# Start-up reordering: GPSIMD constant set-up, the `constants` thresholds that consumers wait for, and early DMA issue on the scalar and sync queues

A Trainium2 kernel in raw Bass, reviewed for correctness before it was run.

## The reference

~~~python
import numpy as np
import jax
import jax.numpy as jnp
def _softmax(x, axis=-1):
    return jax.nn.softmax(x, axis=axis)
def _gelu(x):
    return jax.nn.gelu(x, approximate=True)
def _silu(x):
    return jax.nn.silu(x)
def _sigmoid(x):
    return jax.nn.sigmoid(x)
def _layernorm(x, axis=-1, eps=1e-05):
    m = jnp.mean(x, axis=axis, keepdims=True)
    v = jnp.var(x, axis=axis, keepdims=True)
    return (x - m) / jnp.sqrt(v + eps)
def _scatter_add(tgt, idx, src, axis=0):
    return tgt.at[idx].add(src)
def _segment_sum(src, seg, n):
    return jax.ops.segment_sum(src, seg, n)
kernel_name = 'mk_cond_seq_d4_seqx_r8_6e42ae'
def setup_inputs(seed: int=0):
    np.random.seed(seed)
    _w = jnp.asarray
    def _rec_inputs():
        import jax
        import jax.numpy as jnp
        _rk = jax.random.key(seed)
        x = -1.528e-05 + 0.9999 * jax.random.normal(jax.random.fold_in(_rk, 1), (32, 32, 256), jnp.float32)
        _lenS = 32 - jax.random.randint(jax.random.fold_in(_rk, 7), (32,), 0, max(1, 32 // 4) + 1, jnp.int32)
        _lenS2 = 32 - jax.random.randint(jax.random.fold_in(_rk, 8), (32,), 0, max(1, 32 // 4) + 1, jnp.int32)
        itok_B_1_2 = jax.random.randint(jax.random.fold_in(_rk, 11), (32,), 1, 3, jnp.int32)
        itok_B_17_1546 = jax.random.randint(jax.random.fold_in(_rk, 13), (32,), 17, 1547, jnp.int32)
        return (x, itok_B_1_2, itok_B_17_1546, _lenS)
    x, itok_B_1_2, itok_B_17_1546, _lenS = _rec_inputs()
    def _L0_cond_setup():
        import jax, jax.numpy as jnp
        import numpy as np
        H = 256
        K = 128
        R = 3
        B = 8
        S = 256
        LN_EPS = 1e-05
        key = jax.random.key(seed)
        ks = jax.random.split(key, 8)
        sd_d = 1.0 / np.sqrt(H)
        sd_u = 1.0 / np.sqrt(K)
        return {'role': jax.random.randint(ks[0], (B,), 0, R), 'hidden_states': jax.random.normal(ks[1], (B, S, H), dtype=jnp.float32), 'W_down': jax.random.uniform(ks[2], (R, H, K), jnp.float32, -sd_d, sd_d), 'b_down': jax.random.uniform(ks[3], (R, K), jnp.float32, -sd_d, sd_d), 'W_up': jax.random.uniform(ks[4], (R, K, H), jnp.float32, -sd_u, sd_u), 'b_up': jax.random.uniform(ks[5], (R, H), jnp.float32, -sd_u, sd_u), 'gamma': jnp.ones((R, H), jnp.float32), 'beta': jnp.zeros((R, H), jnp.float32)}
    _L0_cond_all = _L0_cond_setup()
    _L0_cond_in = {k: v for k, v in _L0_cond_all.items() if k in ('W_down', 'b_down', 'W_up', 'b_up', 'gamma', 'beta')}
    del _L0_cond_all
    def _L1_cond_setup():
        import jax, jax.numpy as jnp
        import numpy as np
        B, T, V = (8, 64, 256)
        H = 4 * V
        key = jax.random.key(seed)
        ks = jax.random.split(key, 16)
        s = lambda n: 1.0 / np.sqrt(n)
        inp = {'x': jax.random.uniform(ks[0], (B, T, V), dtype=jnp.float32), 'lens': jax.random.randint(ks[1], (B,), 1, T, dtype=jnp.int64), 'target_codes': jax.random.randint(ks[2], (B,), 0, V, dtype=jnp.int64), 'Wq': jax.random.normal(ks[3], (V, V), jnp.float32) * s(V), 'Wk': jax.random.normal(ks[4], (V, V), jnp.float32) * s(V), 'Wv': jax.random.normal(ks[5], (V, V), jnp.float32) * s(V), 'Wp': jax.random.normal(ks[6], (V, V), jnp.float32) * s(V), 'bp': jnp.zeros((V,), jnp.float32), 'cW1': jax.random.normal(ks[7], (V, H), jnp.float32) * s(V), 'cb1': jnp.zeros((H,), jnp.float32), 'cW2': jax.random.normal(ks[8], (H, V), jnp.float32) * s(H), 'cb2': jnp.zeros((V,), jnp.float32), 'mW1': jax.random.normal(ks[9], (2 * V, H), jnp.float32) * s(2 * V), 'mb1': jnp.zeros((H,), jnp.float32), 'mW2': jax.random.normal(ks[10], (H, V), jnp.float32) * s(H), 'mb2': jnp.zeros((V,), jnp.float32)}
        return inp
    _L1_cond_all = _L1_cond_setup()
    _L1_cond_in = {k: v for k, v in _L1_cond_all.items() if k in ('Wq', 'Wk', 'Wv', 'Wp', 'bp', 'cW1', 'cb1', 'cW2', 'cb2', 'mW1', 'mb1', 'mW2', 'mb2')}
    del _L1_cond_all
    def _L2_cond_setup():
        import jax, jax.numpy as jnp
        import numpy as np
        H = 256
        K = 128
        R = 3
        B = 8
        S = 256
        LN_EPS = 1e-05
        key = jax.random.key(seed)
        ks = jax.random.split(key, 8)
        sd_d = 1.0 / np.sqrt(H)
        sd_u = 1.0 / np.sqrt(K)
        return {'role': jax.random.randint(ks[0], (B,), 0, R), 'hidden_states': jax.random.normal(ks[1], (B, S, H), dtype=jnp.float32), 'W_down': jax.random.uniform(ks[2], (R, H, K), jnp.float32, -sd_d, sd_d), 'b_down': jax.random.uniform(ks[3], (R, K), jnp.float32, -sd_d, sd_d), 'W_up': jax.random.uniform(ks[4], (R, K, H), jnp.float32, -sd_u, sd_u), 'b_up': jax.random.uniform(ks[5], (R, H), jnp.float32, -sd_u, sd_u), 'gamma': jnp.ones((R, H), jnp.float32), 'beta': jnp.zeros((R, H), jnp.float32)}
    _L2_cond_all = _L2_cond_setup()
    _L2_cond_in = {k: v for k, v in _L2_cond_all.items() if k in ('W_down', 'b_down', 'W_up', 'b_up', 'gamma', 'beta')}
    del _L2_cond_all
    def _L3_cond_setup():
        import jax, jax.numpy as jnp
        import numpy as np
        B, S, H = (8, 256, 256)
        BN = 128
        E = 3
        LN_EPS = 1e-05
        key = jax.random.key(seed)
        ks = jax.random.split(key, 8)
        stream = jax.random.randint(ks[0], (B,), 0, E, dtype=jnp.int32)
        hidden_states = jax.random.normal(ks[1], (B, S, H), dtype=jnp.float32)
        W_down = jax.random.normal(ks[2], (E, H, BN), dtype=jnp.float32) * 0.02
        b_down = jnp.zeros((E, BN), dtype=jnp.float32)
        W_up = jax.random.normal(ks[3], (E, BN, H), dtype=jnp.float32) * 0.02
        b_up = jnp.zeros((E, H), dtype=jnp.float32)
        ln_w = jnp.ones((E, H), dtype=jnp.float32)
        ln_b = jnp.zeros((E, H), dtype=jnp.float32)
        return {'stream': stream, 'hidden_states': hidden_states, 'W_down': W_down, 'b_down': b_down, 'W_up': W_up, 'b_up': b_up, 'ln_w': ln_w, 'ln_b': ln_b}
    _L3_cond_all = _L3_cond_setup()
    _L3_cond_in = {k: v for k, v in _L3_cond_all.items() if k in ('W_down', 'b_down', 'W_up', 'b_up', 'ln_w', 'ln_b')}
    del _L3_cond_all
    return {'x': x, 'itok_B_1_2': itok_B_1_2, 'itok_B_17_1546': itok_B_17_1546, '_lenS': _lenS, 'L0_cond_W_down': _L0_cond_in['W_down'], 'L0_cond_b_down': _L0_cond_in['b_down'], 'L0_cond_W_up': _L0_cond_in['W_up'], 'L0_cond_b_up': _L0_cond_in['b_up'], 'L0_cond_gamma': _L0_cond_in['gamma'], 'L0_cond_beta': _L0_cond_in['beta'], 'L1_cond_Wq': _L1_cond_in['Wq'], 'L1_cond_Wk': _L1_cond_in['Wk'], 'L1_cond_Wv': _L1_cond_in['Wv'], 'L1_cond_Wp': _L1_cond_in['Wp'], 'L1_cond_bp': _L1_cond_in['bp'], 'L1_cond_cW1': _L1_cond_in['cW1'], 'L1_cond_cb1': _L1_cond_in['cb1'], 'L1_cond_cW2': _L1_cond_in['cW2'], 'L1_cond_cb2': _L1_cond_in['cb2'], 'L1_cond_mW1': _L1_cond_in['mW1'], 'L1_cond_mb1': _L1_cond_in['mb1'], 'L1_cond_mW2': _L1_cond_in['mW2'], 'L1_cond_mb2': _L1_cond_in['mb2'], 'L2_cond_W_down': _L2_cond_in['W_down'], 'L2_cond_b_down': _L2_cond_in['b_down'], 'L2_cond_W_up': _L2_cond_in['W_up'], 'L2_cond_b_up': _L2_cond_in['b_up'], 'L2_cond_gamma': _L2_cond_in['gamma'], 'L2_cond_beta': _L2_cond_in['beta'], 'L3_cond_W_down': _L3_cond_in['W_down'], 'L3_cond_b_down': _L3_cond_in['b_down'], 'L3_cond_W_up': _L3_cond_in['W_up'], 'L3_cond_b_up': _L3_cond_in['b_up'], 'L3_cond_ln_w': _L3_cond_in['ln_w'], 'L3_cond_ln_b': _L3_cond_in['ln_b']}
def reference(x, itok_B_1_2, itok_B_17_1546, _lenS, L0_cond_W_down, L0_cond_b_down, L0_cond_W_up, L0_cond_b_up, L0_cond_gamma, L0_cond_beta, L1_cond_Wq, L1_cond_Wk, L1_cond_Wv, L1_cond_Wp, L1_cond_bp, L1_cond_cW1, L1_cond_cb1, L1_cond_cW2, L1_cond_cb2, L1_cond_mW1, L1_cond_mb1, L1_cond_mW2, L1_cond_mb2, L2_cond_W_down, L2_cond_b_down, L2_cond_W_up, L2_cond_b_up, L2_cond_gamma, L2_cond_beta, L3_cond_W_down, L3_cond_b_down, L3_cond_W_up, L3_cond_b_up, L3_cond_ln_w, L3_cond_ln_b):
    import jax
    import jax.numpy as jnp
    def _L0_cond_ref(role, hidden_states, W_down, b_down, W_up, b_up, gamma, beta):
        import jax, jax.numpy as jnp
        import numpy as np
        H = 256
        K = 128
        R = 3
        B = 8
        S = 256
        LN_EPS = 1e-05
        h = jnp.einsum('bsh,bhk->bsk', hidden_states, W_down[role]) + b_down[role][:, None, :]
        h = jax.nn.gelu(h, approximate=False)
        u = jnp.einsum('bsk,bkh->bsh', h, W_up[role]) + b_up[role][:, None, :]
        y = hidden_states + u
        mean = jnp.mean(y, axis=-1, keepdims=True)
        var = jnp.mean(jnp.square(y - mean), axis=-1, keepdims=True)
        yn = (y - mean) * jax.lax.rsqrt(var + LN_EPS)
        return yn * gamma[role][:, None, :] + beta[role][:, None, :]
    def _L1_cond_ref(x, lens, target_codes, Wq, Wk, Wv, Wp, bp, cW1, cb1, cW2, cb2, mW1, mb1, mW2, mb2):
        import jax, jax.numpy as jnp
        import numpy as np
        B, T, V = (8, 64, 256)
        H = 4 * V
        scale = V ** (-0.5)
        q = x @ Wq
        k = x @ Wk
        v = x @ Wv
        attn = jnp.einsum('btd,bTd->btT', q, k) * scale
        attn = jax.nn.softmax(attn, axis=-1)
        attn_out = jnp.einsum('btT,bTd->btd', attn, v) @ Wp + bp
        target_embed = jax.nn.one_hot(target_codes, V, dtype=x.dtype)[:, None, :]
        cms_out = jax.nn.gelu(attn_out @ cW1 + cb1, approximate=False) @ cW2 + cb2
        cms_out = cms_out + target_embed
        concat = jnp.concatenate([attn_out, cms_out], axis=-1)
        modifier = jax.nn.gelu(concat @ mW1 + mb1, approximate=False) @ mW2 + mb2
        out = jnp.clip(x + cms_out + modifier, 0.0, 1.0)
        return out
    def _L2_cond_ref(role, hidden_states, W_down, b_down, W_up, b_up, gamma, beta):
        import jax, jax.numpy as jnp
        import numpy as np
        H = 256
        K = 128
        R = 3
        B = 8
        S = 256
        LN_EPS = 1e-05
        h = jnp.einsum('bsh,bhk->bsk', hidden_states, W_down[role]) + b_down[role][:, None, :]
        h = jax.nn.gelu(h, approximate=False)
        u = jnp.einsum('bsk,bkh->bsh', h, W_up[role]) + b_up[role][:, None, :]
        y = hidden_states + u
        mean = jnp.mean(y, axis=-1, keepdims=True)
        var = jnp.mean(jnp.square(y - mean), axis=-1, keepdims=True)
        yn = (y - mean) * jax.lax.rsqrt(var + LN_EPS)
        return yn * gamma[role][:, None, :] + beta[role][:, None, :]
    def _L3_cond_ref(stream, hidden_states, W_down, b_down, W_up, b_up, ln_w, ln_b):
        import jax, jax.numpy as jnp
        import numpy as np
        B, S, H = (8, 256, 256)
        BN = 128
        E = 3
        LN_EPS = 1e-05
        Wd = W_down[stream]
        bd = b_down[stream]
        Wu = W_up[stream]
        bu = b_up[stream]
        g = ln_w[stream]
        b = ln_b[stream]
        residual = hidden_states
        h = jnp.einsum('bsh,bhk->bsk', hidden_states, Wd) + bd[:, None, :]
        h = jax.nn.gelu(h, approximate=False)
        h = jnp.einsum('bsk,bkh->bsh', h, Wu) + bu[:, None, :]
        h = residual + h
        mean = jnp.mean(h, axis=-1, keepdims=True)
        var = jnp.mean(jnp.square(h - mean), axis=-1, keepdims=True)
        h = (h - mean) * jax.lax.rsqrt(var + LN_EPS)
        return h * g[:, None, :] + b[:, None, :]
    x = _L0_cond_ref(itok_B_1_2, x, L0_cond_W_down, L0_cond_b_down, L0_cond_W_up, L0_cond_b_up, L0_cond_gamma, L0_cond_beta)
    x = _L1_cond_ref(x, _lenS, itok_B_17_1546, L1_cond_Wq, L1_cond_Wk, L1_cond_Wv, L1_cond_Wp, L1_cond_bp, L1_cond_cW1, L1_cond_cb1, L1_cond_cW2, L1_cond_cb2, L1_cond_mW1, L1_cond_mb1, L1_cond_mW2, L1_cond_mb2)
    x = _L2_cond_ref(itok_B_1_2, x, L2_cond_W_down, L2_cond_b_down, L2_cond_W_up, L2_cond_b_up, L2_cond_gamma, L2_cond_beta)
    x = _L3_cond_ref(itok_B_1_2, x, L3_cond_W_down, L3_cond_b_down, L3_cond_W_up, L3_cond_b_up, L3_cond_ln_w, L3_cond_ln_b)
    return x
_drawn_inputs = setup_inputs
def setup_inputs(seed=0):
    import zlib
    import numpy as np
    out = dict(_drawn_inputs(seed))
    spreads = {'L0_cond_gamma': (1.0, 0.2),
     'L0_cond_beta': (0.0, 0.1),
     'L1_cond_bp': (0.0, 0.1),
     'L1_cond_cb1': (0.0, 0.1),
     'L1_cond_cb2': (0.0, 0.1),
     'L1_cond_mb1': (0.0, 0.1),
     'L1_cond_mb2': (0.0, 0.1),
     'L2_cond_gamma': (1.0, 0.2),
     'L2_cond_beta': (0.0, 0.1),
     'L3_cond_b_down': (0.0, 0.68),
     'L3_cond_b_up': (0.0, 0.1),
     'L3_cond_ln_w': (1.0, 0.2),
     'L3_cond_ln_b': (0.0, 0.1)}
    factors = {'L0_cond_b_down': 3.024}
    for name, (base, spread) in spreads.items():
        noise = np.random.default_rng([zlib.crc32(name.encode()), seed]).standard_normal(out[name].shape)
        drawn = base * np.exp(spread * noise) if base else spread * noise
        out[name] = jnp.asarray(drawn.astype(out[name].dtype))
    for name, factor in factors.items():
        out[name] = (out[name] * factor).astype(out[name].dtype)
    return out
~~~

## The kernel before

This version passed the check below.

Parts that the change does not touch are left out, as marked.

~~~python
from contextlib import ExitStack
import concourse.bass as bass
from concourse import mybir
F32 = mybir.dt.float32
F32R = mybir.dt.float32r
I32 = mybir.dt.int32
U32 = mybir.dt.uint32
ALU = mybir.AluOpType
ACT = mybir.ActivationFunctionType
X_AXIS = mybir.AxisListType.X
P = 128
B, S, D = 32, 32, 256
N = B * S
R = 3
KD = D // P
HID = 4 * D
JT = HID // P
HALF = N // 2
G = HALF // P
WB = P // S
WIN = N // P
MESSY = (4, 5)
FULL = WIN - len(MESSY)
PASSES = FULL + 2 * len(MESSY)
ORDER = {0: (0, 1, 2, 3, 6, 7, 4, 5), 2: tuple(range(WIN)), 3: tuple(range(WIN))}
HALF_FULL = 4
LN_EPS = 1e-5
SCALE = float(D) ** -0.5
BD, GAMMA0, BETA0, GAMMA2, BETA2 = (0, 1, 2), 3, 5, 7, 9
PER_ROLE = 11
BP = PER_ROLE * R
CB1, CB2 = BP + KD, BP + KD + JT
MB1, MB2 = CB2 + KD, CB2 + KD + JT
ROWS = MB2 + KD
XSLOTS, YSLOTS, WSLOTS, TSLOTS = 3, 4, 4, 8
LOAD_BANKS = (2, 2, 1, 2, 1, 2, 1, 2)
PROJECT_BANKS, SCORE_BANKS = (0, 4), (2, 7)
PHASES = ((0, HALF), (HALF, HALF), (0, HALF), (HALF, HALF // 2), (HALF + HALF // 2, HALF // 2))
STAGE = 3
# ... lines 40 to 116 left out
def build(nc, a, out):
    steps = plan()
    with ExitStack() as ctx:
# ... lines 120 to 129 left out
        def sem(name):
            return ctx.enter_context(nc.semaphore(name))
        bank = [ctx.enter_context(nc.psum_tensor(f"bank{b}", [P, 512], F32)) for b in range(8)]
# ... lines 133 to 411 left out
        def _(sp):
            sp.dma_start(roles_i[:, :], a["itok_B_1_2"].partition_broadcast(P)).then_inc(ids_in, 16)
            sp.dma_start(role_col_i[:, 0:1], a["itok_B_1_2"].rearrange("(b o) -> b o", o=1)).then_inc(ids_in, 16)
            sp.dma_start(role_col_i[:, 1:2], a["itok_B_17_1546"].rearrange("(b o) -> b o", o=1)).then_inc(ids_in, 16)
            for n, pair in enumerate((("L1_cond_Wq", "L1_cond_Wk"), ("L1_cond_Wv", "L1_cond_Wp"))):
                for m, w in enumerate(pair):
                    sp.dma_start(tiled(n)[:, KD * m:KD * (m + 1), :],
                                 a[w].rearrange("(k p) n -> p k n", p=P)).then_inc(stage_in[n], 16)
            def piece(p):
                slot, _ = filling(p)
                src, view, _ = pieces[p]
                if p == 1:
                    sp.wait_ge(wT_ps, 2)
                elif p == 2:
                    sp.wait_ge(fold_ps, KD)
                elif p > 2:
                    sp.wait_ge(w_ready, p - STAGE + 1)
                sp.dma_start(view(slot), src).then_inc(stage_in[slot], 16)
            role = {}
            def load_role(column):
                role[column] = sp.value_load(chunk_role_i[0:1, column:column + 1], min_val=0, max_val=R - 1)
            def adapter_weights(layer, n):
                c, column = passes_of(layer)[n]
                if layer == 3:
                    slot, down, up, done = n % WSLOTS, wdB, wuB, wB_in
                    if n >= WSLOTS:
                        sp.wait_ge(upB_ps, place_of(3, passes_of(3)[n - WSLOTS][0]) + 1)
                else:
                    i = n + (PASSES if layer else 0)
                    slot, down, up, done = i % WSLOTS, wdA, wuA, wA_in
                    if i >= WSLOTS:
                        user, m = (0, i - WSLOTS) if i - WSLOTS < PASSES else (2, i - WSLOTS - PASSES)
                        sp.wait_ge(upA_ps, lane_a(user, passes_of(user)[m][0]) + 1)
                r = role[column]
                sp.dma_start(down[slot][:, :, :],
                             a[down_w[layer]].rearrange("r (k p) n -> r p k n", p=P)[bass.ds(r, 1), :, :, :]
                             .rearrange("r p k n -> (r p) k n")).then_inc(done[slot], 16)
                sp.dma_start(up[slot][:, :],
                             a[up_w[layer]][bass.ds(r, 1), :, :].rearrange("r p n -> (r p) n")).then_inc(done[slot], 16)
            sp.wait_ge(constants, 1)
            for m, w in enumerate(("L0_cond_b_up", "L2_cond_b_up", "L3_cond_b_up")):
                sp.dma_start(bu_rows[0:2 * R, m, :],
                             a[w].unsqueeze(0).to_broadcast([2, R, D])).then_inc(bu_late_in if m else bu_in, 16)
            sp.wait_ge(chunks_ready, 1)
            for n in range(PASSES):
                if n == FULL:
                    sp.wait_ge(rest_roles_ready, 1)
                load_role(passes_of(0)[n][1])
                adapter_weights(0, n)
                if n in (4, 7):
                    piece((4, 7).index(n))
            for name, w in (("gamma3", "L3_cond_ln_w"), ("beta3", "L3_cond_ln_b")):
                sp.dma_start(table[name][:, :, :], a[w].partition_broadcast(P)).then_inc(tables_in, 16)
            piece(2)
            piece(3)
            for n in range(WSLOTS):
                adapter_weights(2, n)
                adapter_weights(3, n)
            for p in range(4, len(pieces)):
                piece(p)
            for n in range(WSLOTS, PASSES):
                adapter_weights(2, n)
                adapter_weights(3, n)
        @block.tensor
        def _(pe):
            read = [None] * 8
            def take(b, done, value):
                if read[b]:
                    pe.wait_ge(*read[b])
                read[b] = (done, value)
            def split_matmul(dst, w, x, first, last):
                pe.matmul(dst, w[0], x[0], start=first, stop=False)
                pe.matmul(dst, w[0], x[1], start=False, stop=False)
                return pe.matmul(dst, w[1], x[0], start=False, stop=last)
            def vectors():
                pe.wait_ge(constants, 1)
                pe.wait_ge(vectors_in, (3 + 4 * KD) * 16)
                pe.wait_ge(mlp_vectors_in, 5 * 16)
                take(0, vectors_ready, 1)
                pe.transpose(bank[0][:, 0:ROWS], vec_rows[:, :], ident[0:ROWS, 0:ROWS]).then_inc(vectors_ps, 1)
            def find_order():
                pe.wait_ge(sorts_ready, 1)
                take(1, rows_in_ready, 1)
                pe.matmul(bank[1][:, 0:FULL], seat[:, :], rows_of[:, :], start=True, stop=True).then_inc(order_ps, 1)
            def rest():
                pe.wait_ge(rest_sorts_ready, 1)
                pe.wait_ge(spread_ready, 1)
                take(0, rest_ready, 1)
                pe.matmul(bank[0][:, 0:4], seat2[:, :], rest_values[:, :], start=True, stop=True)
                pe.matmul(bank[0][:, 8:8 + 2 * WB], spread[:, 0, :], sorts[:, 16:24],
                          start=True, stop=True).then_inc(rest_ps, 1)
            def chunk_vectors():
                pe.wait_ge(role_hot_ready, 1)
                pe.wait_ge(vectors_in, (3 + 4 * KD) * 16)
                take(5, chunk_vecs_ready, 1)
                pe.matmul(bank[5][:, 0:PER_ROLE * FULL], vec_rows[0:PER_ROLE * R, :],
                          role_pick[:, :, :].rearrange("p v c -> p (v c)"), start=True, stop=True).then_inc(chunk_vecs_ps, 1)
            def seq_vectors():
                pe.wait_ge(seq_hot_ready, 1)
                take(0, seq_vecs_ready, 1)
                pe.matmul(bank[0][:, 0:PER_ROLE * 2 * WB], vec_rows[0:PER_ROLE * R, :],
                          seq_pick[:, :, :].rearrange("p v c -> p (v c)"), start=True, stop=True).then_inc(seq_vecs_ps, 1)
            def codes_sorted():
                pe.wait_ge(code_sorts_ready, 1)
                take(6, codes_ready, 1)
                pe.matmul(bank[6][:, 0:B], spread[:, 1, :], sorts[:, :], start=True, stop=True).then_inc(codes_ps, 1)
            def fold_transpose(part):
                pe.wait_ge(constants, 1)
                for n, (slot, half) in ((0, (0, 0)), (1, (0, 1))) if part == 0 else ((2, (1, 0)),):
                    pe.wait_ge(stage_in[slot], 32)
                    take(2 + n, wT_ready, n + 1)
                    for i in range(KD):
                        for t in range(KD):
                            tr = pe.transpose(bank[2 + n][:, t * D + i * P:t * D + (i + 1) * P],
                                              tiled(slot)[:, KD * half + i, t * P:(t + 1) * P], ident[:, :])
                    tr.then_inc(wT_ps, 1)
            def fold(n, m):
                left, right = (("q", "k"), ("v", None))[n]
                if m == 0:
                    take(2 * n + 1, fold_ready, n + 1)
                    pe.wait_ge(wT_ready, 2 + n)
                for t in range(KD):
                    moving = wT[right][:, t, :] if right else tiled(1)[:, KD + t, :]
                    mm = pe.matmul(bank[2 * n + 1][:, m * D:(m + 1) * D], wT[left][:, t, m * P:(m + 1) * P],
                                   moving, start=(t == 0), stop=(t == KD - 1))
                if m == KD - 1:
                    mm.then_inc(fold_ps, 1)
            def load(layer, c):
                if layer:
# ... lines 541 to 545 left out
                for m in range(KD):
                    tr = pe.transpose(bank[b][:, m * P:(m + 1) * P], x_tok[n][:, m * P:(m + 1) * P], ident[:, :])
                tr.then_inc(xT_ps, 1)
            def down(layer, c):
# ... lines 550 to 565 left out
                for m in range(KD):
                    pe.matmul(bank[b][:, m * P:(m + 1) * P], x[:, m, :], ident[:, :], start=(m == 0), stop=False,
                              is_transpose=True, skip_group_check=True)
                pe.matmul(bank[b][:, 0:D], hot[:, c, :], bu[:, (0, 2, 3).index(layer), :], start=False, stop=True,
                          skip_group_check=True)
                for part, n in enumerate(turns):
# ... lines 572 to 597 left out
            def values(h):
                pe.wait_ge(fold_ready, 2)
                pe.wait_ge(x1_split, h + 1)
                for q in range(2):
# ... lines 602 to 607 left out
                    mm.then_inc(values_ps, 1)
            def pair(base, w, x, done, read_by, h):
                for m in range(KD):
                    take(base + m, read_by, KD * h + m + 1)
# ... lines 612 to 660 left out
                            take(m, x2_ready, KD * (phase - 2) + m + 1)
                    pe.wait_ge(w_ready, 4 if phase < 2 else 10)
                width = PHASES[phase][1]
                for q in range(JT // 2) if phase < 3 else (part,):
                    tiles = (2 * q, 2 * q + 1)
                    pe.wait_ge(g_ready, phase * JT + tiles[-1] + 1)
                    for m in range(KD):
                        for k in tiles:
                            mm = split_matmul(bank[m][:, 0:width], [v[:, k, m * P:(m + 1) * P] for v in w],
                                              [v[:, k, 0:width] for v in g], k == 0, k == JT - 1)
                        if k == JT - 1:
                            mm.then_inc(outer_ps, 1)
            do = {"vectors": vectors, "order": find_order, "rest": rest, "chunk_vecs": chunk_vectors, "seq_vecs": seq_vectors,
                  "codes": codes_sorted, "fold_transpose": fold_transpose, "fold": fold,
                  "load": load, "down": down, "up": up, "turn": turn, "values": values, "project": project, "scores": scores, "mix": mix,
                  "hidden": hidden, "outer": outer}
            for name, *args in steps:
                if name in do:
                    do[name](*args)
        @block.scalar
        def _(act):
            act.wait_ge(constants, 2)
            act.activation(gelu_first[:, :], part_col[:, :], ACT.Gelu)
            act.wait_ge(ids_in, 48)
            act.copy(spread[:, 0, :], role_col_i[:, 0:1].to_broadcast([B, P]))
            act.copy(spread[:, 1, :], role_col_i[:, 1:2].to_broadcast([B, P])).then_inc(spread_ready, 1)
            for kind, w in enumerate(("L0_cond_b_down", "L2_cond_b_down", "L3_cond_b_down")):
                act.dma_start(vec_rows[R * kind:R * (kind + 1), :], a[w]).then_inc(vectors_in, 16)
            for v, w in ((GAMMA0, "L0_cond_gamma"), (BETA0, "L0_cond_beta"), (GAMMA2, "L2_cond_gamma"),
                         (BETA2, "L2_cond_beta")):
                for m in range(KD):
                    act.dma_start(vec_rows[R * (v + m):R * (v + m + 1), :],
                                  a[w][:, m * P:(m + 1) * P]).then_inc(vectors_in, 16)
            def chunk_vectors():
                act.wait_ge(chunk_vecs_ps, 1)
                act.copy(chunk_vecs[:, :, :].rearrange("p v c -> p (v c)"),
                         bank[5][:, 0:PER_ROLE * FULL]).then_inc(chunk_vecs_ready, 1)
            def seq_vectors():
                act.wait_ge(seq_vecs_ps, 1)
                act.copy(seq_vecs[:, :, :].rearrange("p v c -> p (v c)"),
                         bank[0][:, 0:PER_ROLE * 2 * WB]).then_inc(seq_vecs_ready, 1)
            def vectors():
                act.wait_ge(vectors_ps, 1)
                act.copy(vecs[:, :], bank[0][:, 0:ROWS]).then_inc(vectors_ready, 1)
            def fold_transpose(part):
                for n, w in ((0, "q"), (1, "k")) if part == 0 else ((2, "v"),):
                    act.wait_ge(wT_ps, n + 1)
                    act.copy(wT[w][:, :, :].rearrange("p t n -> p (t n)"), bank[2 + n][:, :]).then_inc(wT_ready, 1)
            def fold(n, m):
                if m < KD - 1:
                    return
                act.wait_ge(fold_ps, n + 1)
                act.copy((wqk, wvp)[n][0][:, :, :].rearrange("p k n -> p (k n)"), bank[2 * n + 1][:, :]).then_inc(fold_high, 1)
            def load(layer, c):
                if layer:
# ... lines 716 to 718 left out
                if n >= XSLOTS:
                    act.wait_ge(downA_ps, n - XSLOTS + 1)
                act.copy(xA[n % XSLOTS][:, :, :].rearrange("p k n -> p (k n)"),
                         bank[LOAD_BANKS[n]][:, 0:D]).then_inc(xA_ready, 1)
            def down(layer, c):
# ... lines 724 to 728 left out
                else:
# ... lines 730 to 733 left out
                    dst, done, raw = hA[i % XSLOTS], hA_ready, hA_raw
                kind = (0, 2, 3).index(layer)
                if c not in MESSY:
                    act.activation(dst[:, 0, :], bank[chain_bank(layer, c)][:, D:D + P], ACT.Gelu,
                                   bias=chunk_vecs[:, BD[kind], full_column(c):full_column(c) + 1]).then_inc(done, 1)
                    return
                for part in range(2):
                    n = (c - MESSY[0]) * WB + part * (WB - 1)
                    ins = act.activation(dst[:, part, :], bank[chain_bank(layer, c)][:, D + part * P:D + (part + 1) * P],
                                         ACT.Gelu, bias=seq_vecs[:, BD[kind], n:n + 1])
                ins.then_inc(raw, 1)
            def turn0(c):
# ... lines 746 to 766 left out
            def values(h):
                for q in range(2):
                    act.wait_ge(values_ps, 2 * h + q + 1)
                    act.copy(values_tok[h][:, 2 * q:2 * q + 2, :].rearrange("p g n -> p (g n)"),
                             bank[2 + q][:, :]).then_inc(values_ready, 1)
            def project(h):
                if h:
                    act.wait_ge(scores_ps, h)
                for m in range(KD):
                    act.wait_ge(project_ps, KD * h + m + 1)
                    act.copy(y_T[:, m, :], bank[PROJECT_BANKS[h] + m][:, :]).then_inc(y_ready, 1)
            def scores(h):
                act.wait_ge(dots_ready, h + 1)
# ... lines 780 to 786 left out
            def hidden(phase, j):
# ... lines 788 to 791 left out
                if n >= 2:
                    act.wait_ge(g_ready, n - 1)
                act.activation(g_full[n % 2][:, 0:width], bank[b][:, 0:width], ACT.Gelu, bias=bias)
                if phase and j == 0:
                    act.wait_ge(outer_ps, KD * phase)
                act.activation(g[0][:, j, 0:width], bank[b][:, 0:width], ACT.Gelu,
                               bias=bias).then_inc(g_high, 1)
            def outer(phase, part):
                if phase < 2:
                    if phase:
                        act.wait_ge(outer_ps, 2 * KD)
                    for m in range(KD):
                        act.wait_ge(cms_full_ready, KD * phase + m + 1)
                        act.copy(cms[phase][0][:, m, :], cms_full[:, m, :]).then_inc(cms_high, 1)
            do = {"vectors": vectors, "chunk_vecs": chunk_vectors, "seq_vecs": seq_vectors, "fold_transpose": fold_transpose, "fold": fold,
                  "load": load, "down": down, "turn": lambda layer, c: (turn2 if layer else turn0)(c), "values": values,
                  "project": project, "scores": scores, "mix": mix,
                  "hidden": hidden, "outer": outer}
            for name, *args in steps:
                if name in do:
                    do[name](*args)
        @block.vector
        def _(dve):
            own = [0]
            def link(ins):
                own[0] += 1
                ins.then_inc(dve_own, 1)
                dve.wait_ge(dve_own, own[0])
            def then(ins):
                own[0] += 1
                ins.then_inc(dve_own, 1)
                dve.wait_ge(dve_own, own[0] - 1)
            def find_windows():
                dve.wait_ge(constants, 2)
                dve.tensor_scalar(past_third[:, :], third_row[:, :], part_col[:, 0:1], None, ALU.is_le)
                link(dve.tensor_scalar(past[:, :], seq_from[:, :], part_col[:, 0:1], None, ALU.is_le))
                then(dve.tensor_tensor(third_mask[:, :], past_third[:, 0:PER_ROLE], past_third[:, 1:PER_ROLE + 1],
                                       ALU.subtract))
                then(dve.tensor_reduce(third_of[:, :], past_third[:, 1:PER_ROLE + 1], X_AXIS, ALU.add))
                link(dve.tensor_reduce(seq_col[:, :], past[:, :], X_AXIS, ALU.add))
                dve.scalar_tensor_tensor(out=row_role[:, :], in0=third_of[:, :], scalar=-float(R), in1=part_col[:, :],
                                         op0=ALU.mult, op1=ALU.add)
                link(dve.scalar_tensor_tensor(out=tok_col[:, :], in0=seq_col[:, :], scalar=-float(S),
                                              in1=part_col[:, :], op0=ALU.mult, op1=ALU.add))
                link(dve.tensor_scalar(low_row[:, :], tok_col[:, :], float(R), -1.0, ALU.is_ge, ALU.mult))
                dve.scalar_tensor_tensor(out=role_row_of[:, :], in0=low_row[:, :], scalar=float(R),
                                         in1=tok_col[:, :], op0=ALU.mult, op1=ALU.add)
                dve.tensor_scalar(lower[:, :], count_row[0:B, :], part_col[0:B, 0:1], None, ALU.is_lt)
                dve.wait_ge(ids_in, 48)
                then(dve.tensor_scalar(roles[:, :], roles_i[:, :], 0.0, float(R - 1), ALU.max, ALU.min))
                then(dve.tensor_scalar(role_col[:, :], role_col_i[:, 0:1], 0.0, float(R - 1), ALU.max, ALU.min))
                then(dve.tensor_tensor(is_role[:, :, :], roles[:, :].unsqueeze(1).to_broadcast([P, R, B]),
                                       count_row[:, 0:R].unsqueeze(2).to_broadcast([P, R, B]), ALU.is_equal))
                then(dve.scalar_tensor_tensor(out=same[:, :], in0=roles[0:B, :], scalar=role_col[:, 0:1],
                                              in1=lower[:, :], op0=ALU.is_equal, op1=ALU.mult))
                then(dve.tensor_reduce(counts[:, 0:R], is_role[:, :, :], X_AXIS, ALU.add))
                then(dve.tensor_reduce(counts[0:B, R:R + 1], same[:, :], X_AXIS, ALU.add))
                then(dve.tensor_scalar(role_of[:, :], count_row[0:B, 0:R], role_col[:, 0:1], None, ALU.is_equal))
                link(dve.tensor_tensor(more[:, :, :], counts[:, :].unsqueeze(2).to_broadcast([P, R + 1, 8]),
                                       four_row[:, :].unsqueeze(1).to_broadcast([P, R + 1, 8]), ALU.is_gt))
                link(dve.tensor_reduce(fours[:, :], more[:, :, :], X_AXIS, ALU.add))
                dve.tensor_scalar(bounds[:, 1:2], fours[:, 0:1], float(FULL), None, ALU.min)
# ... lines 854 to 858 left out
                then(dve.tensor_scalar(seat[:, :].rearrange("p (w s) -> p w s", s=S),
                                       count_row[0:B, 0:WB].unsqueeze(2).to_broadcast([B, WB, S]), in_four[:, 0:1],
                                       None, ALU.is_equal))
                link(dve.tensor_reduce(range_of[:, :], picks[:, :, :], X_AXIS, ALU.add))
                dve.tensor_scalar(window_of[:, :], count_row[0:B, 0:FULL], range_of[:, 0:1], fours[0:B, R:R + 1],
                                  ALU.subtract, ALU.is_equal)
                link(dve.scalar_tensor_tensor(out=is_full[:, :], in0=fours[0:B, R:R + 1], scalar=range_of[:, 0:1],
                                              in1=range_of[:, 1:2], op0=ALU.add, op1=ALU.is_lt))
                dve.tensor_scalar(rows_of[:, :], window_of[:, :], is_full[:, 0:1], row_col[0:B, 0:1],
                                  ALU.mult, ALU.mult).then_inc(sorts_ready, 1)
                link(dve.tensor_scalar(over[:, :], count_row[:, 0:FULL], bounds[:, 1:2], None, ALU.is_ge))
                link(dve.scalar_tensor_tensor(out=chunk_role[:, 0:FULL], in0=count_row[:, 0:FULL], scalar=bounds[:, 2:3],
                                              in1=over[:, :], op0=ALU.is_ge, op1=ALU.add))
                dve.tensor_copy(chunk_role_i[:, 0:FULL], chunk_role[:, 0:FULL]).then_inc(chunks_ready, 1)
                link(dve.tensor_scalar(role_hot[:, :], chunk_role[0:PER_ROLE * R, 0:FULL], row_role[0:PER_ROLE * R, 0:1],
                                       None, ALU.is_equal))
                dve.tensor_tensor(role_pick[:, :, :],
                                  role_hot[:, :].unsqueeze(1).to_broadcast([PER_ROLE * R, PER_ROLE, FULL]),
                                  third_mask[0:PER_ROLE * R, :].unsqueeze(2).to_broadcast([PER_ROLE * R, PER_ROLE, FULL]),
                                  ALU.mult).then_inc(role_hot_ready, 1)
            def find_order():
# ... lines 880 to 883 left out
                dve.tensor_copy(hot[:, 0:MESSY[0], :], hot_col[:, 0:MESSY[0]].unsqueeze(2)
                                .to_broadcast([P, MESSY[0], P])).then_inc(hot_ready, 1)
            def sort_rest():
                link(dve.tensor_tensor(taken[:, :], bounds[0:B, 1:R + 1], bounds[0:B, 0:R], ALU.subtract))
# ... lines 888 to 912 left out
            def rest():
# ... lines 914 to 928 left out
                dve.tensor_tensor(keep[:, :, 1, :], by_window, by_window[:, :, 0:1].to_broadcast([P, 2, WB]),
                                  ALU.not_equal).then_inc(rest_ready, 1)
                link(dve.tensor_scalar(hot_rest[:, :], rest_role[:, :], role_row_of[:, 0:1], None, ALU.is_equal))
                dve.tensor_copy(hot[:, MESSY[0]:MESSY[1] + 1, :].rearrange("p w (j s) -> p (w j) s", s=S),
                                hot_rest[:, :].unsqueeze(2).to_broadcast([P, 2 * WB, S]))
                dve.tensor_copy(hot[:, MESSY[1] + 1:WIN, :], hot_col[:, MESSY[0]:FULL].unsqueeze(2)
                                .to_broadcast([P, FULL - MESSY[0], P])).then_inc(hot_ready, 1)
            def sort_codes():
                dve.tensor_scalar(full_window[:, :], window_of[:, :], is_full[:, 0:1], None, ALU.mult)
# ... lines 938 to 951 left out
            def first_bias():
                dve.wait_ge(bu_in, 16)
                dve.tensor_copy(bu_high[:, 0, :], bu_rows[:, 0, :]).then_inc(bu_high_ready, 1)
                dve.wait_ge(bu_high_ready, 1)
                dve.scalar_tensor_tensor(out=bu[:, 0, :], in0=bu_high[:, 0, :].bitcast(F32), scalar=low_row[:, 0:1],
                                         in1=bu_rows[:, 0, :], op0=ALU.mult, op1=ALU.add).then_inc(bu_ready, 1)
            def fold(n):
                dve.wait_ge(fold_high, n + 1)
# ... lines 960 to 963 left out
            def late_biases():
                dve.wait_ge(bu_late_in, 2 * 16)
                dve.tensor_copy(bu_high[:, 1:R, :], bu_rows[:, 1:R, :]).then_inc(bu_high_ready, 1)
                dve.wait_ge(bu_high_ready, 2)
                dve.scalar_tensor_tensor(out=bu[:, 1:R, :], in0=bu_high[:, 1:R, :].bitcast(F32),
                                         scalar=low_row[:, 0:1], in1=bu_rows[:, 1:R, :],
                                         op0=ALU.mult, op1=ALU.add).then_inc(bu_late_ready, 1)
            def weights(p):
# ... lines 972 to 977 left out
                if p == 8:
                    dve.wait_ge(hidden_ps, 2 * JT)
                dve.wait_ge(stage_in[slot], 16 * fill + (16 if slot < 2 else 0))
                dve.tensor_copy(parts[0], view(slot)).then_inc(w_high, 1)
            def moments(y, st, mv, var, k, done):
# ... lines 983 to 994 left out
            def down(layer, c):
# ... lines 996 to 1004 left out
                dve.tensor_tensor(h, h, keep[:, c - MESSY[0], :, :].rearrange("p k j -> p (k j)").unsqueeze(2)
                                  .to_broadcast([P, 2 * WB, S]), ALU.mult).then_inc(done, 1)
            def turn(layer, c):
                if c not in MESSY:
# ... lines 1009 to 1082 left out
            def soften(h):
# ... lines 1084 to 1090 left out
                else:
                    dve.wait_ge(constants, 3)
                for q in range(WB):
                    lo, hi = S * q, S * (q + 1)
# ... lines 1095 to 1109 left out
            def outer(phase, part):
# ... lines 1111 to 1113 left out
                if phase < 2:
                    if phase:
                        dve.wait_ge(sum_ready, KD)
                    for m in range(KD):
                        dve.wait_ge(outer_ps, KD * phase + m + 1)
                        dve.tensor_tensor(cms_full[:, m, :].rearrange("p (b s) -> p b s", s=S),
                                          bank[m][:, :].rearrange("p (b s) -> p b s", s=S),
                                          target[:, m, h * (B // 2):(h + 1) * (B // 2)].unsqueeze(2).to_broadcast([P, B // 2, S]),
                                          ALU.add).then_inc(cms_full_ready, 1)
                    for m in range(KD):
# ... lines 1124 to 1130 left out
                        dve.wait_ge(outer_ps, KD * phase + m + 1)
                        part = x1T[:, m, lo:lo + width]
                        dve.scalar_tensor_tensor(out=part, in0=bank[m][:, 0:width],
                                                 scalar=vecs[:, MB2 + m:MB2 + m + 1], in1=part,
                                                 op0=ALU.add, op1=ALU.add).then_inc(x2_ready, 1)
            find_windows()
            do = {"order": lambda: (find_order(), sort_rest(), first_bias(), sort_codes()), "fold_low": fold, "rest": rest,
                   "codes": targets,
                  "weights": weights, "load": load, "down": down, "turn": turn, "up": up, "center": center, "finish": finish,
                  "split": split, "scores": scores, "probs": soften, "mix": mix,
                  "hidden": hidden, "outer": outer}
            for name, *args in steps:
                if name in do:
                    do[name](*args)
        @block.gpsimd
        def _(pool):
            own = [0]
            def link(ins):
                own[0] += 1
                ins.then_inc(pool_own, 1)
                pool.wait_ge(pool_own, own[0])
            link(pool.memset(ident[:, :], 0.0))
            link(pool.memset(bu_rows[:, :, :], 0.0))
            pool.affine_select(out=ident[:, :], in_=ident[:, :], compare_op=ALU.not_equal, fill=1.0, base=0,
                               pattern=[[-1, P]], channel_multiplier=1).then_inc(constants, 1)
            def iota(dst, pattern, base=0, mult=0):
                return pool.iota(dst, pattern, base=base, channel_multiplier=mult,
                                 allow_small_or_imprecise_dtypes=True)
            iota(count_row[:, :], [[1, B]])
            iota(part_col[:, :], [[0, 1]], 0, 1)
            iota(seq_from[:, :], [[S, WB - 1]], S, 0)
            iota(four_row[:, :], [[WB, 8]], WB - 1, 0)
            iota(third_row[:, :], [[R, PER_ROLE + 1]])
            iota(row_col[:, :], [[0, 1]], 0, S)
            pool.memset(counts[:, :], 0.0)
            link(pool.memset(bounds[:, :], 0.0))
            pool.memset(bounds[:, R:R + 1], float(FULL))
            iota(part_col2[:, :], [[0, 1]], P, 1)
            pool.memset(power[:, :], -0.5).then_inc(constants, 1)
            for row, w, n in ((BP, "L1_cond_bp", KD), (CB1, "L1_cond_cb1", JT), (CB2, "L1_cond_cb2", KD),
                              (MB1, "L1_cond_mb1", JT), (MB2, "L1_cond_mb2", KD)):
                pool.dma_start(vec_rows[row:row + n, :], a[w].rearrange("(n p) -> n p", p=P)).then_inc(mlp_vectors_in, 16)
            def weights(p):
                slot, _ = filling(p)
                _, view, parts = pieces[p]
                pool.wait_ge(w_high, p + 1)
                pool.tensor_tensor(parts[1], view(slot), parts[0].bitcast(F32), ALU.subtract).then_inc(w_ready, 1)
            def gather(c):
                n, column = place_of(0, c), row_column(c)
                pool.indirect_dma_start(
                    out=x_tok[n][:, :], out_offset=None, in_=a["x"].rearrange("b s d -> (b s) d"),
                    in_offset=bass.IndirectOffsetOnAxis(ap=from_row_i[:, column:column + 1], axis=0)
                    ).then_inc(x_in[n], 16)
            def find_order():
                pool.wait_ge(rows_in_ready, 1)
                for c in ORDER[0][0:FULL]:
                    gather(c)
                    if c == 3:
                        pool.memset(probs_T[:, :, :], 0.0).then_inc(constants, 1)
            def rest():
                pool.wait_ge(rest_rows_ready, 1)
                for c in MESSY:
                    gather(c)
            def fold_low(n):
                if n == 0:
                    return
                pool.wait_ge(token_roles_ready, 1)
                for name, w in (("gamma3", "L3_cond_ln_w"), ("beta3", "L3_cond_ln_b")):
                    for m in range(len(MESSY)):
                        pool.indirect_dma_start(
                            out=token_table[name][m][:, :], out_offset=None, in_=a[w],
                            in_offset=bass.IndirectOffsetOnAxis(ap=token_role_i[:, m:m + 1], axis=0)
                            ).then_inc(token_tables_in, 16)
            def rstd(var, k, ready, n, done):
                pool.wait_ge(ready, n)
                pool.tensor_tensor(var[:, k, 1:2], var[:, k, 0:1], power[:, :], ALU.pow).then_inc(done, 1)
            def up(layer, c):
                if layer == 3:
# ... lines 1209 to 1212 left out
            def finish(layer, c):
                column = row_column(c)
                pool.wait_ge(out_ready, c + 1)
                pool.indirect_dma_start(
                    out=out.rearrange("b s d -> (b s) d"),
                    out_offset=bass.IndirectOffsetOnAxis(ap=from_row_i[:, column:column + 1], axis=0),
                    in_=yB[c % YSLOTS][:, :], in_offset=None,
                    bounds_check=N - 1, oob_is_err=False).then_inc(out_done[c % YSLOTS], 16)
            def outer(phase, part):
                if phase < 2:
                    for m in range(KD):
                        pool.wait_ge(cms_full_ready, KD * phase + m + 1)
                        half = x1T[:, m, phase * HALF:(phase + 1) * HALF]
                        pool.tensor_tensor(half, half, cms_full[:, m, :], ALU.add).then_inc(sum_ready, 1)
            do = {"order": find_order, "rest": rest, "fold_low": fold_low, "weights": weights, "up": up, "finish": finish, "outer": outer}
            for name, *args in steps:
                if name in do:
                    do[name](*args)
            for k in range(YSLOTS):
                pool.wait_ge(out_done[k], 16 * len(range(k, WIN, YSLOTS)))
def kernel(**inputs):
    import numpy as np
# ... lines 1235 to 1238 left out
    for name, value in inputs.items():
# ... lines 1240 to 1243 left out
        aps[name] = nc.dram_tensor(f"in_{name}", v.shape, mybir.dt.from_np(v.dtype), kind="ExternalInput").ap()
    out = nc.dram_tensor("out", (B, S, D), F32, kind="ExternalOutput").ap()
# ... lines 1246 to 1248 left out
~~~

## The change

The change shortens the start of the kernel. GPSIMD builds the small index constants that the role sort needs first and signals `constants` 1 after them. The identity and the zeroed `bu_rows` follow under `constants` 2. The scalar queue issues its vector loads before its first activation, and the sync queue fetches the first MLP weight piece before it waits for the chunk roles.

~~~diff
--- before.py
+++ after.py
@@ -447,20 +447,21 @@
                              a[down_w[layer]].rearrange("r (k p) n -> r p k n", p=P)[bass.ds(r, 1), :, :, :]
                              .rearrange("r p k n -> (r p) k n")).then_inc(done[slot], 16)
                 sp.dma_start(up[slot][:, :],
                              a[up_w[layer]][bass.ds(r, 1), :, :].rearrange("r p n -> (r p) n")).then_inc(done[slot], 16)
-            sp.wait_ge(constants, 1)
+            sp.wait_ge(constants, 2)
             for m, w in enumerate(("L0_cond_b_up", "L2_cond_b_up", "L3_cond_b_up")):
                 sp.dma_start(bu_rows[0:2 * R, m, :],
                              a[w].unsqueeze(0).to_broadcast([2, R, D])).then_inc(bu_late_in if m else bu_in, 16)
+            piece(0)
             sp.wait_ge(chunks_ready, 1)
             for n in range(PASSES):
                 if n == FULL:
                     sp.wait_ge(rest_roles_ready, 1)
                 load_role(passes_of(0)[n][1])
                 adapter_weights(0, n)
-                if n in (4, 7):
-                    piece((4, 7).index(n))
+                if n == 7:
+                    piece(1)
             for name, w in (("gamma3", "L3_cond_ln_w"), ("beta3", "L3_cond_ln_b")):
                 sp.dma_start(table[name][:, :, :], a[w].partition_broadcast(P)).then_inc(tables_in, 16)
             piece(2)
             piece(3)
@@ -483,9 +484,9 @@
                 pe.matmul(dst, w[0], x[0], start=first, stop=False)
                 pe.matmul(dst, w[0], x[1], start=False, stop=False)
                 return pe.matmul(dst, w[1], x[0], start=False, stop=last)
             def vectors():
-                pe.wait_ge(constants, 1)
+                pe.wait_ge(constants, 2)
                 pe.wait_ge(vectors_in, (3 + 4 * KD) * 16)
                 pe.wait_ge(mlp_vectors_in, 5 * 16)
                 take(0, vectors_ready, 1)
                 pe.transpose(bank[0][:, 0:ROWS], vec_rows[:, :], ident[0:ROWS, 0:ROWS]).then_inc(vectors_ps, 1)
@@ -515,9 +516,9 @@
                 pe.wait_ge(code_sorts_ready, 1)
                 take(6, codes_ready, 1)
                 pe.matmul(bank[6][:, 0:B], spread[:, 1, :], sorts[:, :], start=True, stop=True).then_inc(codes_ps, 1)
             def fold_transpose(part):
-                pe.wait_ge(constants, 1)
+                pe.wait_ge(constants, 2)
                 for n, (slot, half) in ((0, (0, 0)), (1, (0, 1))) if part == 0 else ((2, (1, 0)),):
                     pe.wait_ge(stage_in[slot], 32)
                     take(2 + n, wT_ready, n + 1)
                     for i in range(KD):
@@ -678,20 +679,20 @@
                 if name in do:
                     do[name](*args)
         @block.scalar
         def _(act):
-            act.wait_ge(constants, 2)
-            act.activation(gelu_first[:, :], part_col[:, :], ACT.Gelu)
-            act.wait_ge(ids_in, 48)
-            act.copy(spread[:, 0, :], role_col_i[:, 0:1].to_broadcast([B, P]))
-            act.copy(spread[:, 1, :], role_col_i[:, 1:2].to_broadcast([B, P])).then_inc(spread_ready, 1)
             for kind, w in enumerate(("L0_cond_b_down", "L2_cond_b_down", "L3_cond_b_down")):
                 act.dma_start(vec_rows[R * kind:R * (kind + 1), :], a[w]).then_inc(vectors_in, 16)
             for v, w in ((GAMMA0, "L0_cond_gamma"), (BETA0, "L0_cond_beta"), (GAMMA2, "L2_cond_gamma"),
                          (BETA2, "L2_cond_beta")):
                 for m in range(KD):
                     act.dma_start(vec_rows[R * (v + m):R * (v + m + 1), :],
                                   a[w][:, m * P:(m + 1) * P]).then_inc(vectors_in, 16)
+            act.wait_ge(constants, 1)
+            act.activation(gelu_first[:, :], part_col[:, :], ACT.Gelu)
+            act.wait_ge(ids_in, 48)
+            act.copy(spread[:, 0, :], role_col_i[:, 0:1].to_broadcast([B, P]))
+            act.copy(spread[:, 1, :], role_col_i[:, 1:2].to_broadcast([B, P])).then_inc(spread_ready, 1)
             def chunk_vectors():
                 act.wait_ge(chunk_vecs_ps, 1)
                 act.copy(chunk_vecs[:, :, :].rearrange("p v c -> p (v c)"),
                          bank[5][:, 0:PER_ROLE * FULL]).then_inc(chunk_vecs_ready, 1)
@@ -821,9 +822,9 @@
                 own[0] += 1
                 ins.then_inc(dve_own, 1)
                 dve.wait_ge(dve_own, own[0] - 1)
             def find_windows():
-                dve.wait_ge(constants, 2)
+                dve.wait_ge(constants, 1)
                 dve.tensor_scalar(past_third[:, :], third_row[:, :], part_col[:, 0:1], None, ALU.is_le)
                 link(dve.tensor_scalar(past[:, :], seq_from[:, :], part_col[:, 0:1], None, ALU.is_le))
                 then(dve.tensor_tensor(third_mask[:, :], past_third[:, 0:PER_ROLE], past_third[:, 1:PER_ROLE + 1],
                                        ALU.subtract))
@@ -1148,26 +1149,26 @@
             def link(ins):
                 own[0] += 1
                 ins.then_inc(pool_own, 1)
                 pool.wait_ge(pool_own, own[0])
-            link(pool.memset(ident[:, :], 0.0))
-            link(pool.memset(bu_rows[:, :, :], 0.0))
-            pool.affine_select(out=ident[:, :], in_=ident[:, :], compare_op=ALU.not_equal, fill=1.0, base=0,
-                               pattern=[[-1, P]], channel_multiplier=1).then_inc(constants, 1)
             def iota(dst, pattern, base=0, mult=0):
                 return pool.iota(dst, pattern, base=base, channel_multiplier=mult,
                                  allow_small_or_imprecise_dtypes=True)
-            iota(count_row[:, :], [[1, B]])
             iota(part_col[:, :], [[0, 1]], 0, 1)
             iota(seq_from[:, :], [[S, WB - 1]], S, 0)
+            iota(third_row[:, :], [[R, PER_ROLE + 1]])
+            iota(count_row[:, :], [[1, B]])
             iota(four_row[:, :], [[WB, 8]], WB - 1, 0)
-            iota(third_row[:, :], [[R, PER_ROLE + 1]])
-            iota(row_col[:, :], [[0, 1]], 0, S)
             pool.memset(counts[:, :], 0.0)
             link(pool.memset(bounds[:, :], 0.0))
             pool.memset(bounds[:, R:R + 1], float(FULL))
+            iota(row_col[:, :], [[0, 1]], 0, S).then_inc(constants, 1)
+            link(pool.memset(ident[:, :], 0.0))
+            pool.memset(bu_rows[:, :, :], 0.0)
+            pool.affine_select(out=ident[:, :], in_=ident[:, :], compare_op=ALU.not_equal, fill=1.0, base=0,
+                               pattern=[[-1, P]], channel_multiplier=1).then_inc(constants, 1)
             iota(part_col2[:, :], [[0, 1]], P, 1)
-            pool.memset(power[:, :], -0.5).then_inc(constants, 1)
+            pool.memset(power[:, :], -0.5)
             for row, w, n in ((BP, "L1_cond_bp", KD), (CB1, "L1_cond_cb1", JT), (CB2, "L1_cond_cb2", KD),
                               (MB1, "L1_cond_mb1", JT), (MB2, "L1_cond_mb2", KD)):
                 pool.dma_start(vec_rows[row:row + n, :], a[w].rearrange("(n p) -> n p", p=P)).then_inc(mlp_vectors_in, 16)
             def weights(p):
~~~

## The check

The check is the build for the chip, then a run in the instruction-level simulator with its race detector on. The run must end, and the outputs must be finite and agree with the reference within bounds. The ways it can end:

A. it passes
B. a data race: two accesses to the same memory (SBUF, PSUM or DRAM) that nothing orders, a PSUM bank conflict among them
C. a semaphore race: a wait that different increments can meet, or an increment or clear that is not ordered with a wait and can change what the wait sees
D. deadlock or hang: instructions wait on each other for ever, whether the build finds the cycle, the simulator stops, or the run times out
E. NaN or inf turns up in an output or on the way
F. wrong values: finite, but they differ from the reference by more than the check allows
G. a read of memory that was never written or still holds another tile's data, or an access out of bounds
H. the build refuses the kernel: no space, an operand or instruction that the hardware rules do not allow, or a check of the builder such as low-precision accumulation
I. the chip stops the program with an error

## The review, before the run

**`constants` counts.** The old order gave 1 after `ident` and `bu_rows`, 2 after `power`, and 3 after `probs_T`. The new order gives 1 at `iota(row_col...)`, 2 at the `affine_select`, and 3 still at `probs_T`. All three increments come from GPSIMD in program order, so no wait can be met by the wrong one, and `dve.wait_ge(constants, 3)` is still reachable.

**Covered by 1.** `part_col`, `seq_from`, `third_row`, `count_row`, `four_row`, `counts`, `bounds` and `row_col` are all written at or before the increment. `find_windows` and `gelu_first` read only from this group in the lines shown. The overlapping `bounds` memsets are still linked. An increment that covers earlier unlinked GPSIMD writes was already relied on before the change.

**Covered by 2.** `bu_rows` loses its link, but the later `affine_select` signals for it, and the sync queue now waits for 2 before its DMAs. DVE reaches `bu_rows` through `bu_in` and `bu_late_in`, so the zero rows are ordered too. The memset of `ident` is still linked to the select that rewrites it. `vectors` and `fold_transpose` on PE wait for 2. `load` has no visible wait on `constants`. It used to inherit `ident` through DVE's wait for 2, and now needs one of those two steps to run earlier on PE, which is likely but not shown.

**Covered by nothing.** `iota(part_col2...)` and `pool.memset(power[:, :], -0.5)` now come after the second increment, and neither carries one.

- `power` is read by `rstd`: `pool.tensor_tensor(var[:, k, 1:2], var[:, k, 0:1], power[:, :], ALU.pow)`. The old path was the `power` memset, then `constants` 2, then DVE, then the moments' `ready`, then GPSIMD. DVE now waits for 1, which precedes the memset, so that path is gone.
- `part_col2` holds partition + 128. It is presumably the second half of the one-hot in `targets` on DVE. DVE's only later visible wait on `constants` is for 3, in `soften`. Whether the codes step runs before that is not shown.

**Possible replacement paths.**

- Apart from `rstd`'s own, the next GPSIMD compute increments are `probs_T` (observed in `soften`) and `w_ready`. The sync queue first observes `w_ready` at `piece(3)`, after all layer 0 adapter loads. Neither returns to GPSIMD before a layer 0 `rstd`.
- An `rstd` completion would cover `part_col2` for later DVE work, but the first `rstd` itself reads `power`.
- The GPSIMD-issued `mlp_vectors_in` loads and the `x_in` gathers do lead on to PE and DVE. They help only if issuing a DMA proves that earlier GPSIMD compute has completed, which is doubtful.

Same-engine order is not an adequate fence. The code itself links `ident` and `bounds` on GPSIMD. The Trainium skill's GPSIMD Engine Reference says that consecutive Pool instructions do not act as a barrier between the Q7 cores. In real time both writes finish long before their readers, so values should be right. A detector working from ordering would still object.

**Scalar queue.** The 11 loads fill rows of `vec_rows` that nothing else initialises. PE still waits for `(3 + 4 * KD) * 16` = 176, which matches 11 increments of 16. Safe.

**Sync queue.** `piece(0)` has no wait and goes to a free stage slot. `piece(1)` keeps its place at `n == 7` and its wait on `wT_ps`. The `stage_in` totals do not change, and no new wait closes a cycle.

**Shapes and numerics.** No operand, dtype, shape or PSUM bank changes. Uninitialised reads are unlikely given the timing.

**Least trust.** The tail `iota(part_col2...)` and `pool.memset(power...)`, which used to sit under `constants` 2 and now sit under no increment. `ident` in `load` comes next.

A 0.25, B 0.67, C 0.02, D 0.02, E 0.01, F 0.01, G 0.01, H 0.01, I 0.00

Forecast: B

## The result

The version failed with a data race.

~~~text
RaceCondition: Single-core race (core 0)
READ(power_70) without proper synchronization with prior op WRITE(power_70) which is Pool instruction #19, but this READ is only synchronized with Pool instructions through #17.
Prior Instruction I-2916 :  PL Memset out=[dt.float32@power_70_set:[[1, 128], [1, 1]]] mode=Const constant=3204448256 
Current Instruction I-2950 :  PL TensorTensor wait:S[varA_ready]>=1 out=[dt.float32@rstdA_161_set+1:[[8, 128], [1, 1]]] in=[dt.float32@rstdA_161_set:[[8, 128], [1, 1]], dt.float32@power_70_set:[[1, 128], [1, 1]]] op=AluOpType.pow  update:S[rstdA_ready]++1
~~~

## The repair

A later version passed the same check. Against the failing version:

~~~diff
--- before.py
+++ after.py
@@ -1156,24 +1156,24 @@
             iota(part_col[:, :], [[0, 1]], 0, 1)
             iota(seq_from[:, :], [[S, WB - 1]], S, 0)
             iota(third_row[:, :], [[R, PER_ROLE + 1]])
             iota(count_row[:, :], [[1, B]])
             iota(four_row[:, :], [[WB, 8]], WB - 1, 0)
             pool.memset(counts[:, :], 0.0)
             link(pool.memset(bounds[:, :], 0.0))
             pool.memset(bounds[:, R:R + 1], float(FULL))
             iota(row_col[:, :], [[0, 1]], 0, S).then_inc(constants, 1)
+            pool.memset(power[:, :], -0.5)
             link(pool.memset(ident[:, :], 0.0))
             pool.memset(bu_rows[:, :, :], 0.0)
             pool.affine_select(out=ident[:, :], in_=ident[:, :], compare_op=ALU.not_equal, fill=1.0, base=0,
                                pattern=[[-1, P]], channel_multiplier=1).then_inc(constants, 1)
             iota(part_col2[:, :], [[0, 1]], P, 1)
-            pool.memset(power[:, :], -0.5)
             for row, w, n in ((BP, "L1_cond_bp", KD), (CB1, "L1_cond_cb1", JT), (CB2, "L1_cond_cb2", KD),
                               (MB1, "L1_cond_mb1", JT), (MB2, "L1_cond_mb2", KD)):
                 pool.dma_start(vec_rows[row:row + n, :], a[w].rearrange("(n p) -> n p", p=P)).then_inc(mlp_vectors_in, 16)
             def weights(p):
                 slot, _ = filling(p)
                 _, view, parts = pieces[p]
                 pool.wait_ge(w_high, p + 1)
                 pool.tensor_tensor(parts[1], view(slot), parts[0].bitcast(F32), ALU.subtract).then_inc(w_ready, 1)
             def gather(c):
~~~

## Which parts matter

Each of these was run through the same check:

- only the part of the repair at lines 1165 to 1165 (from `link(pool.memset(ident[:, :], 0.0))`) of the failing version: failed with a data race, as before
- only the part of the repair at lines 1170 to 1170 (from `pool.memset(power[:, :], -0.5)`) of the failing version: read memory that it had not written, or went out of bounds ("RuntimeError: Attempt to read data for sbuf tensor power_70 (id: 27) accessed memory that's uninitialized")

## Why

The fault is at the end of GPSIMD's constant set-up. In the failing version the `affine_select` carries the second `.then_inc(constants, 1)`. Behind it stand `iota(part_col2[:, :], [[0, 1]], P, 1)` and `pool.memset(power[:, :], -0.5)`, and neither carries an increment.

Before the change the `power` memset itself raised `constants` to 2, and `find_windows` on DVE began with `dve.wait_ge(constants, 2)`. Everything DVE signalled afterwards therefore implied that `power` was written. That includes the semaphore `rstd` waits for, since the moments code runs on DVE.

The change cut that path in two ways. `find_windows` now waits for 1, which is raised by `iota(row_col...)` before the memset. The value 2 has moved to the `affine_select`, also before the memset. Even a consumer that waits for 2 (sync, or `vectors` and `fold_transpose` on PE) learns nothing about `power`.

The reader is in `rstd`: `pool.tensor_tensor(var[:, k, 1:2], var[:, k, 0:1], power[:, :], ALU.pow)`. The tool names it as I-2950, waiting for `S[varA_ready]>=1`, and gives the memset as Pool instruction #19 with the read synchronised only through #17.

Counting back, if each call is one instruction, `power` is #19, the `part_col2` iota is #18 and the `affine_select` is #17. So the wait does reach back to the increment that makes `constants` 2, through some engine that waited for it, and stops two instructions short. Which chain brings it there is not shown. The sync wait that leads to `bu_in` and DVE's `first_bias` is one possibility; the PE waits are another.

The gathers are issued by GPSIMD after the memset, and the `mlp_vectors_in` loads too. Had the completion of such a DMA counted as proof that earlier GPSIMD compute was done, the read could have been covered past #17 through them. The message shows that no such cover reached it.

The repair moves the memset to just before `link(pool.memset(ident[:, :], 0.0))`. GPSIMD then waits on `pool_own` for the `ident` memset, which stands after the `power` memset. The `affine_select` increment now lies after it as well. The checker counts an engine's instructions as complete through a given number, so either of these covers `power`, and the reported read now follows a completed write. This is real ordering; the access is not hidden from the check.

The two halves of the move are one edit. Adding the early memset and keeping the late one failed with a data race as before, because the late write is still unordered with the read. Deleting the late memset without the early one left `power_70` uninitialised. The repair touches nothing else.

Moving `.then_inc(constants, 1)` from the `affine_select` to the late `power` memset should also restore the order without moving any write. Not run.

`part_col2` stays behind the second increment in the repaired version, which passes. Its readers are therefore ordered there by something else, perhaps a later GPSIMD increment. Its use is in lines left out, so the evidence does not say which.

## On a chip

Harm on a chip is unlikely: the tool shows both accesses covering the same 128 partitions with one element each, and by the Trainium skill's GPSIMD Engine Reference each core serves the same 16 partitions in every instruction, so the cross-core stale read described there does not arise. The read also comes much later, behind a wait on the moments. This rests on that page and the code, no chip run is shown, and the page does not promise that a core's own earlier write has landed without a wait.

## The review in hindsight

The review named the cause and chose the right letter. The deciding step was to list what each value of `constants` covers and find two writes under "Covered by nothing", then to follow `power` to `rstd`: "DVE now waits for 1, which precedes the memset, so that path is gone." It also doubted that issuing a DMA proves earlier GPSIMD compute complete, and the tool's "through #17" bears that doubt out.

It listed `part_col2` beside `power` under "Least trust", though it noted that an `rstd` completion would cover `part_col2` for later DVE work; the repaired version leaves `part_col2` behind the second increment and passes. One flaw is that it leaned on the skill's statement about the Q7 cores, whose hazard is a read of partitions that a different core wrote. `power` is written and read on the same partitions, so that page does not make this case dangerous. What decided it was the missing semaphore path.

## What to carry to other kernels

When an increment moves to an earlier instruction, list every write that it used to cover and that now stands behind it, and check for each one that every reader is ordered behind a compute instruction's increment, or an explicit drain, of the writing engine at or after that write. Include readers on the same engine: here GPSIMD wrote and read `power`, and its order had come from a round trip through another engine's wait. When a consumer's threshold is lowered, recheck everything ordered through that consumer as well as what it reads itself. To move a write, move it whole, since a second copy left behind races just as the first did.
